# A change to a kernel

A Trainium2 kernel in raw Bass. Each change is traced through the code before it is run; then its result is given, and at the end why.

## The inputs

From the reference program:

~~~python
kernel_name = 'mk_flamingo_gated_d4_seqx_r4_7c7bfb'
~~~

The reference program's inputs, by name, type and shape:

~~~text
x: float32 [4, 512, 256]
ctx_1024: float32 [4, 1024, 256]
mask_BxSxS2_bf1: bool [4, 512, 1024]
g_xattn: float32 [4]
g_ffn: float32 [4]
L0_xattn_wq: float32 [256, 256]
L0_xattn_bq: float32 [256]
L0_xattn_wk: float32 [256, 256]
L0_xattn_bk: float32 [256]
L0_xattn_wv: float32 [256, 256]
L0_xattn_bv: float32 [256]
L0_xattn_wo: float32 [256, 256]
L0_xattn_bo: float32 [256]
L0_ffn_w1: float32 [1024, 256]
L0_ffn_b1: float32 [1024]
L0_ffn_w2: float32 [256, 1024]
L0_ffn_b2: float32 [256]
L1_xattn_Wq: float32 [16, 256, 16]
L1_xattn_bq: float32 [16, 16]
L1_xattn_Wk: float32 [16, 256, 16]
L1_xattn_bk: float32 [16, 16]
L1_xattn_Wv: float32 [16, 256, 16]
L1_xattn_bv: float32 [16, 16]
L1_xattn_Wo: float32 [256, 256]
L1_xattn_bo: float32 [256]
L1_ffn_kernel: bfloat16 [256, 256]
L1_ffn_input_scale: float32 [1]
L1_ffn_kernel_scale: float32 [1]
L1_ffn_bias: bfloat16 [256]
L2_xattn_W: float32 [256, 256]
L2_xattn_b: float32 [256]
L2_ffn_W_r: float32 [256, 256]
L2_ffn_W_k: float32 [256, 256]
L2_ffn_W_v: float32 [256, 256]
L2_ffn_mu_r: float32 [256]
L2_ffn_mu_k: float32 [256]
L3_xattn_Wq: float32 [256, 256]
L3_xattn_bq: float32 [256]
L3_xattn_Wk: float32 [256, 256]
L3_xattn_bk: float32 [256]
L3_xattn_Wv: float32 [256, 256]
L3_xattn_bv: float32 [256]
L3_xattn_Wo: float32 [256, 256]
L3_xattn_bo: float32 [256]
L3_ffn_Wqkv: float32 [6, 256, 3072]
L3_ffn_q_scale: float32 [6, 64]
L3_ffn_k_scale: float32 [6, 64]
L3_ffn_Wo: float32 [6, 1024, 256]
L3_ffn_ln_g: float32 [6, 256]
L3_ffn_ln_b: float32 [6, 256]
L3_ffn_W1: float32 [6, 256, 1364]
L3_ffn_b1: float32 [6, 1364]
L3_ffn_W2: float32 [6, 682, 256]
L3_ffn_b2: float32 [6, 256]
~~~

## The kernel

This version passes the check below. Parts that the changes do not touch are left out, as marked.

~~~python
from contextlib import ExitStack
import numpy as np
import concourse.bass as bass
from concourse import mybir
ALU = mybir.AluOpType
ACT = mybir.ActivationFunctionType
AX = mybir.AxisListType
F32 = mybir.dt.float32
F32R = mybir.dt.float32r
BF16 = mybir.dt.bfloat16
FP8 = mybir.dt.float8e4
U8 = mybir.dt.uint8
I32 = mybir.dt.int32
P = 128
B, S, S2, D = 4, 512, 1024, 256
C = D // P
H = 16
HD = D // H
QT = S // P
KT = S2 // P
G4 = H // 4
FF0 = 1024 // P
PAD = 8
ROW = PAD + S
EPS = 1e-5
MASKED = -1e30
PIECE = S // 4
PAIRS = [(0, 0), (0, 1), (0, 2), (1, 0), (1, 1), (2, 0)]
STACK = len(PAIRS) * HD
DEPTH, LHD, WIN = 6, 64, 64
INNER = H * LHD
HID = int(D * 4 * 2 / 3)
HT = -(-HID // P)
VECS = {}
# ... lines 35 to 44 left out
N_VECS = _n
def bc(ap, axis, n):
    dims = [list(d) for d in ap.ap]
    return bass.AP(ap.tensor, ap.offset, dims[:axis] + [[0, n]] + dims[axis:])
class Order:
    def __init__(self, parts):
        self.parts, self.count, self.nth, self.place, self.now = list(parts), {}, {}, {}, 0
        for i, (stage, u) in enumerate(self.parts):
            assert (stage, u) not in self.nth, (stage, u)
            self.count[stage] = self.count.get(stage, 0) + 1
            self.nth[stage, u] = self.count[stage]
            self.place[stage, u] = i
    def walk(self):
        for self.now, (stage, u) in enumerate(self.parts):
            yield stage, u
    def at(self, stage, u):
        assert self.place[stage, u] <= self.now, (stage, u, self.parts[self.now])
        return self.nth[stage, u]
def plan(order, slots, opens, closes):
    free, held, got, turns = [(s, None) for s in slots], {}, {}, {}
    for p in order.parts:
        for key in opens(p):
            slot, before = free.pop(0)
            turns[slot] = turns.get(slot, 0) + 1
            got[key] = (slot, before, turns[slot])
            held[key] = slot
        for key, signal in closes(p):
            free.append((held.pop(key), (signal, order.nth[p])))
    assert not held, held
    return got
class Waiting:
    def __init__(self, engine):
        self.engine, self.met = engine, {}
    def wait_ge(self, sem, value):
        if self.met.get(sem.name, 0) < value:
            self.engine.wait_ge(sem, value)
            self.met[sem.name] = value
class Steps:
    def __init__(self, waits, sem):
        self.waits, self.sem, self.n = waits, sem, 0
    def __call__(self, instruction):
        self.n += 1
        instruction.then_inc(self.sem, 1)
    def join(self):
        self.waits.wait_ge(self.sem, self.n)
LAG = 20
UNITS = [(L, b) for L in (0, 1, 3) for b in range(B)]
GROUPS = [(L, b, g) for L, b in UNITS for g in range(G4)]
JOBS = [(kind, m, n) for m in range(C) for kind, n in (("q", 0), ("k", 0), ("k", 1))]
MEANS = [(0, 2), (1, 3), (4, 5, 6, 7)]
def first_order():
    turn = {}
    def put(t, *parts):
        turn.setdefault(t, []).extend(parts)
# ... lines 99 to 102 left out
    for n, (L, b) in enumerate(UNITS):
# ... lines 104 to 114 left out
            put(t + LAG + 18, ("T", (L, b, g)))
            put(t + LAG + 19, ("sf", (L, b, g)))
            for i in range(QT):
                put(t + LAG + 20 + i, ("R", (L, b, g, i)))
        for k in range(KT // 2):
            put(64 * n + LAG - 9 + 4 * k if n else -1, ("va", (L, b, k)))
        for m, t in ((0, 73), (1, 75 if n + 1 == len(UNITS) else 81)):
            put(64 * n + LAG + t, ("wo", (L, b, m)))
            put(64 * n + LAG + t + 1, ("wa", (L, b, m)))
        if L == 1:
            put(64 * n - 16, ("ml", (b, 0)), ("ml", (b, 1)))
            for i in range(4):
                put(64 * n - 2 + i, ("mc", (b, i)), ("ml", (b, i + 2)))
                put(64 * n + LAG - 12 + 4 * i, ("mc", (b, 4 + i)), *([("ml", (b, 6 + i))] if i < 2 else []))
    def norm(L, b):
        return [[("ln0", (L, b))], [("ln1", (L, b))], [("lq", (L, b))], [("ln2", (L, b))], [("ln3", (L, b))]]
    def project(L, b):
        u = (L, b)
        out = list(zip((0, 2, 6, 7, 8, 10), [[("cx", u)]] + norm(L, b)))
        for j in range(7):
            out.append((12 + 2 * j, [("pj", (L, b, j))] * (j < 6) + [("pk", (L, b, j - 1))] * (j > 0)))
        return out
    def spread(items):
        return [(j * 62 // max(len(items), 30), x) for j, x in enumerate(items)]
    def forward0(b):
        return spread(norm("f0", b) + [[("f0a", (b, i)), ("f0a", (b, i + 1))] for i in range(0, FF0, 2)]
                      + [[], [("f0b", (b, 0))], [("fz", (b, 0)), ("f0b", (b, 1))], [("fz", (b, 1))]])
    def last_norm(b):
        return [[("kp", b)]] + norm("n", b) + [[("cp", b)]]
    def middle(b):
        steps = lambda stage, keys, at: [(t, [(stage, k)]) for t, k in zip(at, keys)]
# ... lines 146 to 150 left out
        out += norm_at("x2", (17, 18, 20, 21))
        out += steps("ep", [(b, m, n) for m in range(C) for n in range(3)], (22, 24, 25, 26, 27, 28))
        tiles = [(b, qt) for qt in range(QT)]
        out += steps("s2", tiles, (29, 33, 37, 41)) + steps("sx", tiles, (30, 34, 38, 42)) + steps("s3", tiles, (31, 35, 39, 43))
        out += steps("t2", tiles, (32, 36, 40, 44)) + steps("v2", tiles, (35, 39, 43, 45))
        out += norm_at("f2", (46, 48, 50, 51)) + [(52, [("mw", b)]), (53, [("mx", b)])]
        out += steps("k2", [(b, m) for m in range(C)], (55, 56)) + steps("kq", [(b, m) for m in range(C)], (56, 57))
        out += steps("r2", [(b, m) for m in range(C)], (57, 58)) + steps("rx", [(b, m) for m in range(C)], (58, 59))
        out += steps("rr", [(b, m, i) for m in range(C) for i in range(2)], (60, 61, 62, 63)) + steps("r3", [(b, m) for m in range(C)], (61, 63))
        return sorted(out, key=lambda x: x[0])
    loads = {2: [("wl", "L1_o")], 6: [("wl", "L3_o")]}
    signs = [[("bA", 0), ("bA", 2)], [("bA", 1), ("bA", 3)], [("bP", 0)], [("bA", 4), ("bA", 5)], [("bP", 1)], [("bA", 6), ("bA", 7)], [], [("bP", 2)]]
    signs += [x for i in (0, 2, 1, 3, 4, 5, 6, 7) for x in ([], [("bS", i)])]
    fill = {0: spread(signs), 2: forward0(0), 3: forward0(1), 4: forward0(2), 5: forward0(3),
            6: middle(0), 7: middle(1), 8: middle(2), 9: middle(3), 10: spread(last_norm(0)), 11: spread(last_norm(1))}
# ... lines 166 to 178 left out
        turns += [(64 * n + j, x) for j, x in fill.get(n, [])]
        turns.append((64 * n + 63, loads.get(n, [])))
    turns += [(64 * 11 + LAG + 24 + j, x) for j, x in enumerate(last_norm(2))]
    turns += [(64 * 12 + LAG + 20, x) for x in last_norm(3)]
    for t, x in turns:
        put(t, *x)
    for t in turn:
        turn[t].sort(key=lambda p: p[0] != "sx")
    return Order(p for t in sorted(turn) for p in turn[t])
def first_part(nc, a, at, s):
    tensor, vector, scalar, gpsimd, sync = nc.tensor, nc.vector, nc.scalar, nc.gpsimd, nc.sync
    PE, V, A, G, SP = at.PE, at.V, at.A, at.G, at.SP
    X, gates, vec, sm, psum, tokens = at.X, at.gates, at.vec, at.sm, at.psum, at.tokens
    ident, ident_b, ones_mean = at.ident, at.ident_b, at.ones_mean
    order = first_order()
    S_ = {name: s(name) for name in (
# ... lines 195 to 206 left out
    with ExitStack() as p1:
        def psb(name, shape, dt=F32):
            return p1.enter_context(nc.sbuf_tensor(name, shape, dt))
        w_att = psb("w_att", [P, 7 * D])
        w_o = psb("w_o", [P, 2, G4 * D])
        arena = psb("arena", [P, 8704])
# ... lines 213 to 215 left out
        cx = psb("ctx", [P, C, S2])
        xn = psb("xn", [P, C, ROW])
# ... lines 218 to 233 left out
        q_dram = {u: nc.dram_tensor(f"q_parts{u[0]}{u[1]}", [D, 3, S], BF16).ap() for u in UNITS}
        k_dram = {u: nc.dram_tensor(f"k_parts{u[0]}{u[1]}", [D, 3, S2], BF16).ap() for u in UNITS}
        w_ff = arena[:, 0:4096]
        hidden = arena[:, 4096:8192].rearrange("p (k n) -> p k n", k=FF0)
# ... lines 238 to 252 left out
        w1 = w_ff[:, 0:FF0 * D].rearrange("p (c n) -> p c n", c=C)
        w2 = w_ff[:, FF0 * D:2 * FF0 * D].rearrange("p (k n) -> p k n", k=FF0)
        wq, wk, wv = (w_att[:, i * 2 * D:(i + 1) * 2 * D].rearrange("p (c n) -> p c n", c=C) for i in range(3))
        wo = {L: w_o[:, i, :].rearrange("p (g n) -> p g n", g=G4) for L, i in ((0, 0), (1, 1), (3, 0))}
        wt = l2_att[:, :].rearrange("p (c n) -> p c n", c=C)
        kst = [st[:, 0:2 * S2].bitcast(BF16).rearrange("p (h n) -> p h n", h=4) for st in stacks]
        qst = [st[:, 2 * S2:3 * S2].bitcast(BF16).rearrange("p (h n) -> p h n", h=4) for st in stacks]
        CLOSES = {"ln1": "ln1_dve", "ln2": "ln2_dve", "ln3": "ln3_dve", "pj": "pj_f", "va": "va_dve", "sh": "sh_dve", "wo": "wo_act", "bP": "bP_act",
                  "f0a": "f0a_act", "f0b": "f0b_act", "m1": "m1_dve", "ep": "ep_act", "v2": "v2_dve", "k2": "k2_dve", "r2": "r2_dve",
                  "r3": "r3_dve"}
        PAIRED = {"M": "M_dve", "E": "E_act", "s2": "s2_act", "t2": "t2_act"}
        def leaves(p, table):
            return [(p, table[p[0]])] if p[0] in table else []
        def takes(p, table):
            return [p] if p[0] in table else []
        def work_opens(p):
            stage, u = p
            names = {"ln0": [("ln", u, 0)], "lq": [("ln", u, 1)], "pj": [("f", u)], "r2": [("sg", u)]}
            return names.get(stage, [])
        def work_closes(p):
            stage, u = p
            names = {"ln2": [(("ln", u, i), "ln2_pe") for i in range(2)], "pk": [(("f", u), "pk_pool")],
                     "r3": [(("sg", u), "r3_dve")]}
            return names.get(stage, [])
        one = plan(order, (6, 7),
                   lambda p: takes(p, CLOSES) + ([("acc", p[1][:3])] if p[0] == "PV" and p[1][3] == 0 else []),
                   lambda p: leaves(p, CLOSES) + ([(("acc", p[1]), "T_act")] if p[0] == "T" else []))
        two = plan(order, (0, 2, 4), lambda p: takes(p, PAIRED), lambda p: leaves(p, PAIRED))
        works = plan(order, range(3), work_opens, work_closes)
        def bank(key):
            return psum[:, one[key][0], :]
        def pair(key):
            return psum[:, two[key][0]:two[key][0] + 2, :]
        def buf(key):
            return work[:, works[key][0], :]
        def left(got, key, waits):
            before = got[key][1]
            if before:
                waits.wait_ge(S_[before[0]], before[1])
        at_ = order.at
        norms = [u for stage, u in order.parts if stage == "ln1"]
        def norm_left(L, b):
            if L in (0, 1, 3):
                return "pj_pe", "pj", (L, b, 3)
            return {"f0": ("f0a_pe", "f0a", (b, FF0 - 1)), "f1": ("q1_dve", "q1", (b, 1)), "x2": ("ep_pe", "ep", (b, 1, 2)),
                    "f2": ("mx_dve", "mx", b), "n": ("cp_dve", "cp", b)}[L]
        def x_after(L, b):
            return {0: None, "f0": ("wo_dve", "wo", (0, b, 1)), 1: ("f0b_dve", "f0b", (b, 1)), "f1": ("wo_dve", "wo", (1, b, 1)),
                    "x2": ("m1_dve", "m1", (b, 1)), "f2": ("v2_dve", "v2", (b, QT - 1)), 3: ("r3_dve", "r3", (b, 1)),
                    "n": ("wo_dve", "wo", (3, b, 1))}[L]
        group_of = {u: n for n, u in enumerate(GROUPS)}
        unit_of = {u: n for n, u in enumerate(UNITS)}
        STACK_DMAS = 16 * (2 * len(PAIRS) + 1)
        tile_of = lambda u: at_("E", u) - 1
        def ctx_tokens(n, of=cx):
            return [of[:, c, n * S:(n + 1) * S] for c in range(C)]
        def tensor_program():
            for stage, u in order.walk():
# ... lines 311 to 329 left out
                elif stage == "pj":
# ... lines 331 to 334 left out
                    if kind == "k":
                        PE.wait_ge(S_["cx_in"], 16 * C * at_("cx", (L, b)))
                    left(one, ("pj", u), PE)
                    w, src = (wq, [xn[:, c, PAD:ROW] for c in range(C)]) if kind == "q" else (wk, ctx_tokens(n))
# ... lines 339 to 409 left out
                        ins = tensor.matmul(bank(("bP", u))[:, 0:n], ones_mean[:, :], part, start=i == 0, stop=i == len(chunks) - 1)
                    ins.then_inc(S_["bP_pe"], 1)
                elif stage == "f0a":
                    b, i = u
                    PE.wait_ge(S_["bS_pool"], 8)
                    PE.wait_ge(S_["ln3_dve"], at_("ln3", ("f0", b)))
                    left(one, ("f0a", u), PE)
                    for c in range(C):
                        ins = tensor.matmul(bank(("f0a", u)), w1[:, c, i * P:(i + 1) * P], xn[:, c, PAD:ROW], start=c == 0, stop=c == C - 1)
                    ins.then_inc(S_["f0a_pe"], 1)
                elif stage == "f0b":
                    b, m = u
                    PE.wait_ge(S_["f0a_act"], at_("f0a", (b, FF0 - 1)))
                    left(one, ("f0b", u), PE)
                    for k in range(FF0):
                        ins = tensor.matmul(bank(("f0b", u)), w2[:, k, m * P:(m + 1) * P], hidden[:, k, :], start=k == 0, stop=k == FF0 - 1)
# ... lines 426 to 432 left out
                        ins = tensor.matmul(bank(("m1", u)), w_ffb[:, c, m * P:(m + 1) * P], xq[:, c, :], start=c == 0, stop=c == C - 1)
# ... lines 434 to 442 left out
                        ins = tensor.matmul(bank(("ep", u)), wt[:, c, m * P:(m + 1) * P], src[c], start=c == 0, stop=c == C - 1)
                    ins.then_inc(S_["ep_pe"], 1)
                elif stage == "s2":
                    b, qt = u
                    PE.wait_ge(S_["ep_act"], at_("ep", (b, 1, 2)))
                    left(two, ("s2", u), PE)
                    for n in range(2):
# ... lines 450 to 467 left out
                            ins = tensor.matmul(bank(("v2", u))[:, m * P:(m + 1) * P], ctok[:, kt, m * P:(m + 1) * P],
                                                pt2[:, kt // 4, kt % 4 * P:(kt % 4 + 1) * P], start=kt == 0, stop=kt == KT - 1)
                    ins.then_inc(S_["v2_pe"], 1)
                elif stage == "k2":
                    b, m = u
                    PE.wait_ge(S_["l2ff_in"], 16)
                    PE.wait_ge(S_["mx_dve"], at_("mx", b))
                    left(one, ("k2", u), PE)
                    for c in range(C):
                        ins = tensor.matmul(bank(("k2", u)), w3[:, 1, c, m * P:(m + 1) * P], mixed[:, 2 + c, :], start=c == 0, stop=c == C - 1)
                    ins.then_inc(S_["k2_pe"], 1)
                elif stage == "r2":
                    b, m = u
                    left(one, ("r2", u), PE)
                    for c in range(C):
                        ins = tensor.matmul(bank(("r2", u)), w3[:, 0, c, m * P:(m + 1) * P], mixed[:, c, :], start=c == 0, stop=c == C - 1)
                    ins.then_inc(S_["r2_pe"], 1)
                elif stage == "r3":
                    b, m = u
                    PE.wait_ge(S_["k2_act"], at_("k2", (b, 1)))
                    left(one, ("r3", u), PE)
                    for c in range(C):
                        ins = tensor.matmul(bank(("r3", u)), w3[:, 2, c, m * P:(m + 1) * P], kact[:, c, :], start=c == 0, stop=c == C - 1)
# ... lines 491 to 516 left out
        def vector_program():
# ... lines 518 to 521 left out
            for stage, u in order.walk():
# ... lines 523 to 540 left out
                elif stage == "va":
                    L, b, k2 = u
                    n = unit_of[L, b]
                    if n:
                        V.wait_ge(S_["PV_pe"], at_("PV", UNITS[n - 1] + (3, 2 * k2 + 1)))
                    V.wait_ge(S_["va_pe"], at_("va", u))
                    for k in range(2):
# ... lines 548 to 654 left out
                    step(vector.tensor_scalar(yq[:, 0:S], bank(("m1", u)), sm("s_both"), None, ALU.mult))
# ... lines 656 to 676 left out
                        ins = vector.scalar_tensor_tensor(out=xs, in0=bank(("v2", u))[:, m * P:(m + 1) * P], scalar=gates[:, 2:3], in1=xs,
                                                          op0=ALU.mult, op1=ALU.add)
# ... lines 679 to 686 left out
                elif stage == "mx":
                    b = u
                    step.join()
                    for i, mu in enumerate(("mu_r", "mu_k")):
                        for c in range(C):
                            dst = mixed[:, 2 * i + c, :]
                            ins = vector.scalar_tensor_tensor(out=dst, in0=xn[:, c, PAD:ROW], scalar=vec(mu, c), in1=dst,
                                                              op0=ALU.mult, op1=ALU.add)
                    ins.then_inc(S_["mx_dve"], 1)
                elif stage == "k2":
                    b, m = u
                    V.wait_ge(S_["k2_pe"], at_("k2", u))
                    vector.tensor_scalar(kact[:, m, :], bank(("k2", u)), 0.0, None, ALU.max).then_inc(S_["k2_dve"], 1)
                elif stage == "r2":
                    V.wait_ge(S_["r2_pe"], at_("r2", u))
                    left(works, ("sg", u), V)
                    vector.tensor_scalar(buf(("sg", u)), bank(("r2", u)), -80.0, None, ALU.max).then_inc(S_["r2_dve"], 1)
                elif stage == "rr":
                    b, m, i = u
                    piece = buf(("sg", (b, m)))[:, i * S // 2:(i + 1) * S // 2]
                    V.wait_ge(S_["r2_act"], at_("r2", (b, m)))
                    step(vector.tensor_scalar(piece, piece, 1.0, None, ALU.add))
                    step.join()
                    step(vector.reciprocal(piece, piece))
                elif stage == "r3":
                    b, m = u
                    sg = buf(("sg", u))
                    step.join()
                    V.wait_ge(S_["r3_pe"], at_("r3", u))
                    step(vector.tensor_tensor(sg, bank(("r3", u)), sg, ALU.mult))
                    step.join()
# ... lines 718 to 726 left out
        def scalar_program():
            for stage, u in order.walk():
# ... lines 729 to 734 left out
                elif stage == "pj":
# ... lines 736 to 741 left out
                    f = buf(("f", u))
                    scalar.activation(f, bank(("pj", u)), ACT.Identity, bias=bias, scale=scale).then_inc(S_["pj_f"], 1)
                    A.wait_ge(S_["pj_f"], at_("pj", u))
                    if i > 2:
# ... lines 746 to 751 left out
                elif stage == "E":
                    i = tile_of(u)
                    A.wait_ge(S_["E_pe"], at_("E", u))
                    if i > 5:
                        A.wait_ge(S_["PV_pe"], (i - 6) // 2 + 1)
                    scalar.activation(probs[:, i % 6, :, :], pair(("E", u)), ACT.Exp).then_inc(S_["E_act"], 1)
                elif stage == "T":
                    L, b, g = u
                    n = group_of[u]
                    A.wait_ge(S_["PV_pe"], at_("PV", (L, b, g, KT - 1)))
                    if n > 3:
                        A.wait_ge(S_["wo_pe"], at_("wo", UNITS[n // 4 - 1] + (1,)))
                    scalar.activation(outs[:, g, :], bank(("acc", (L, b, g))), ACT.Copy).then_inc(S_["T_act"], 1)
                elif stage == "wo":
# ... lines 766 to 780 left out
                    scalar.activation(magnitudes[:, sign_at(u), :], ff_slot(u), ACT.Sign).then_inc(S_["bS_act"], 1)
                elif stage == "f0a":
                    b, i = u
                    A.wait_ge(S_["f0a_pe"], at_("f0a", u))
                    if b:
                        A.wait_ge(S_["f0b_pe"], at_("f0b", (b - 1, 1)))
                    scalar.activation(hidden[:, i, :], bank(("f0a", u)), ACT.Gelu, bias=vec("L0_b1", i)).then_inc(S_["f0a_act"], 1)
                elif stage == "f0b":
                    b, m = u
                    A.wait_ge(S_["f0b_pe"], at_("f0b", u))
                    added_left(A)
                    scalar.activation(added[:, :], bank(("f0b", u)), ACT.Identity, bias=sm("L0_gb2", m),
                                      scale=gates[:, 4:5]).then_inc(S_["f0b_act"], 1)
                elif stage == "ep":
                    b, m, n = u
                    A.wait_ge(S_["ep_pe"], at_("ep", u))
                    A.wait_ge(S_["f0b_pe"], 2 * B)
                    if b:
                        A.wait_ge(S_["r3_pe"], at_("r3", (b - 1, 1)))
                    dst = ex[:, m, :] if n == 2 else eo[:, m, n * S:(n + 1) * S]
                    scalar.activation(dst, bank(("ep", u)), ACT.Identity, bias=vec("L2_b", m)).then_inc(S_["ep_act"], 1)
                elif stage == "sx":
                    b, qt = u
                    A.wait_ge(S_["s2_dve"], at_("s2", u))
                    if qt:
                        A.wait_ge(S_["t2_pe"], at_("t2", (b, qt - 1)))
                    scalar.activation(pr2, pair(("s2", u)), ACT.Exp, bias=stat2[:, 0:1], accum_out=stat2[:, 1:2]).then_inc(S_["s2_act"], 1)
                elif stage == "t2":
                    b, qt = u
                    A.wait_ge(S_["t2_pe"], at_("t2", u))
                    if qt:
                        A.wait_ge(S_["v2_pe"], at_("v2", (b, qt - 1)))
                    scalar.activation(pt2, pair(("t2", u)), ACT.Copy).then_inc(S_["t2_act"], 1)
                elif stage == "kq":
                    b, m = u
                    A.wait_ge(S_["k2_dve"], at_("k2", u))
                    scalar.activation(kact[:, m, :], kact[:, m, :], ACT.Square).then_inc(S_["k2_act"], 1)
                elif stage == "rx":
                    A.wait_ge(S_["r2_dve"], at_("r2", u))
                    scalar.activation(buf(("sg", u)), buf(("sg", u)), ACT.Exp, scale=-1.0).then_inc(S_["r2_act"], 1)
        def added_left(waits):
            i = order.now
            for st, u in reversed(order.parts[:i]):
                if st in ("wo", "f0b"):
                    waits.wait_ge(S_[st + "_dve"], at_(st, u))
                    break
# ... lines 827 to 875 left out
        def sync_program():
            for stage, u in order.walk():
                if stage == "wl":
                    if u in ("L0_att", "L1_att", "L3_att"):
                        L = int(u[1])
# ... lines 881 to 887 left out
                    elif u in ("L0_o", "L1_o", "L3_o"):
                        L = int(u[1])
# ... lines 890 to 951 left out
                elif stage == "xl":
                    b = u
                    if b:
                        SP.wait_ge(S_["v2_pe"], at_("v2", (b - 1, QT - 1)))
                    SP.wait_ge(S_["q1_dve"], at_("q1", (b, 1)))
                    SP.wait_ge(S_["m1_dve"], at_("m1", (b, 1)))
                    for c in range(C):
                        sync.dma_start(cx2[:, c, :], a["ctxT"][c * P:(c + 1) * P, b, :]).then_inc(S_["cx2_in"], 16)
                elif stage == "xt":
                    b = u
                    if b:
                        SP.wait_ge(S_["v2_pe"], at_("v2", (b - 1, QT - 1)))
                    SP.wait_ge(S_["q1_dve"], at_("q1", (b, 1)))
                    sync.dma_start(ctok, a["ctx"][b].rearrange("(t p) n -> p t n", p=P)).then_inc(S_["ctok_in"], 16)
# ... lines 966 to 975 left out
QW = C * 3 * 4 * LHD
FW = C * 2 * HT * P + HT * D
COLS = 3 * 4 * LHD
STAGED = 512
HALF = LHD // 2
def weights_of(d, g, b):
    return d, 1 if b >= B // 2 and g < 2 else 0, g
def last_order():
    turn = {}
    def put(t, *parts):
        turn.setdefault(t, []).extend(parts)
    def load(t, step, name, chunks):
        for n, j in enumerate(chunks):
            put(t + n * step, ("lq", name + (j,)))
# ... lines 990 to 1003 left out
        for stage, lag in (("qkv", 0), ("rot", 1), ("tr", 3), ("sc", 4), ("ex", 4), ("pt", 5), ("pv", 6), ("ot", 7)):
            for tt in range(QT):
                put(4 * n + tt + lag, (stage, (d, g, b, tt)))
        put(4 * n + 11, ("wo", (d, g, b)))
    for d in range(DEPTH):
        for b in range(B):
            r = 64 * d + 32 * (b // 2) + 37 + 14 * (b % 2)
            norm = [r - 1, r, r + 1, r + 2, r + 3, r + 4]
            if (d, b) == (DEPTH - 1, B - 1):
                r -= 6
                norm = [r - 3, r - 2, r - 1, r, r + 4, r + 4]
            for t, stage in zip(norm, ("fo", "fa", "fb", "fy", "fc", "fd")):
                put(t, (stage, (d, b)))
            for i in range(HT):
                put(r + 5 + 3 * (i // 2), ("fh", (d, b, i)))
                put(r + 6 + 3 * (i // 2), ("fg", (d, b, i)))
            for m in range(C):
                put(r + 13 + m, ("fw", (d, b, m)), ("fx", (d, b, m)))
# ... lines 1022 to 1027 left out
def last_part(nc, a, at, s):
    tensor, vector, scalar, gpsimd, sync = nc.tensor, nc.vector, nc.scalar, nc.gpsimd, nc.sync
    PE, V, A, G, SP = at.PE, at.V, at.A, at.G, at.SP
    vec, sm, psum, tokens = at.vec, at.sm, at.psum, at.tokens
    ident, ident_b, ones_mean = at.ident, at.ident_b, at.ones_mean
    order = last_order()
    S_ = {name: s(name) for name in (
# ... lines 1035 to 1039 left out
    with ExitStack() as p2:
        def psb(name, shape, dt=F32):
            return p2.enter_context(nc.sbuf_tensor(name, shape, dt))
# ... lines 1043 to 1065 left out
        ONE = {"qkv": 2, "tr": 1, "pt": 1, "pv": 1, "ot": 1, "wo": 2, "fa": 1, "fb": 1, "fy": 1, "fh": 2, "fw": 1}
        LEAVES = {"qkv": ("sq_act", "qkv_act"), "tr": ("tr_act",), "pt": ("pt_act",), "pv": ("pv_dve",), "ot": ("ot_dve",), "wo": ("add_dve", "add_dve"),
                  "fa": ("fa_dve",), "fb": ("fb_dve",), "fy": ("fy_dve",)}
        ELSEWHERE = {"fh": [("fh", 0, "fh_act")], "fg": [("fh", 1, "fg_dve")], "fx": [("fw", 0, "fx_dve")]}
        def rest(stage, u):
            return stage in ("fh", "fg") and u[2] == HT - 1
        def banks_taken(p):
            return [p + (i,) for i in range(ONE.get(p[0], 0)) if i or not rest(*p)]
        def banks_left(p):
            return ([(p + (i,), sem) for i, sem in enumerate(LEAVES.get(p[0], ()))]
                    + [((st, p[1], i), sem) for st, i, sem in ELSEWHERE.get(p[0], []) if i or not rest(*p)])
        one = plan(order, (2, 3, 4, 5, 6, 7), banks_taken, banks_left)
        two = plan(order, (0,), lambda p: [p[1]] if p[0] == "sc" else [], lambda p: [(p[1], "ex_act")] if p[0] == "ex" else [])
        def use(slots, opens, closes):
            return plan(order, range(slots),
                        lambda p: [(k, p[1][:n]) for st, n, end, ks in opens if p[0] == st and p[1][n:] in end for k in ks],
                        lambda p: [((k, p[1][:n]), sem) for st, n, end, ks, sem in closes if p[0] == st and p[1][n:] in end for k in ks])
        any_ = [()]
# ... lines 1084 to 1092 left out
                      lambda p: [(p[1], "pv_pe")] if p[0] == "pv" else [])
        qry_at = use(1, [("tr", 4, any_, ["q"])], [("sc", 4, any_, ["q"], "sc_pe")])
        prob_at = use(2, [("ex", 4, any_, ["p"])], [("pt", 4, any_, ["p"], "pt_pe")])
        turn_at = use(2, [("pt", 4, any_, ["t"])], [("pv", 4, any_, ["t"], "pv_pe")])
        out_at = use(2, [("pv", 4, any_, ["o"])], [("ot", 4, any_, ["o"], "ot_pe")])
        work_at = use(9, [("qkv", 4, any_, ["sq", "t1", "t2"]), ("fh", 3, any_, ["g"]), ("fo", 2, any_, ["n0"]),
                          ("fa", 2, any_, ["n1", "c0", "c1"])],
                      [("rot", 4, any_, ["sq"], "rot_dve"), ("rot", 4, any_, ["t2"], "rot_pool"), ("tr", 4, any_, ["t1"], "tr_pe"),
                       ("fg", 3, any_, ["g"], "fg_pool"), ("fb", 2, any_, ["n0", "n1"], "fb_pe"), ("fd", 2, any_, ["c0", "c1"], "fc_dve")])
        stat_at = use(6, [("qkv", 4, any_, ["norm"])], [("ex", 4, any_, ["norm"], "ex_act")])
        soft_at = use(4, [("sc", 4, any_, ["soft"])], [("pv", 4, any_, ["soft"], "pv_dve")])
        stage_at = plan(order, range(2), lambda p: [p] if p[0] == "lq" else [], lambda p: [(p, "lq_pool")] if p[0] == "lq" else [])
        at_ = order.at
        def left(got, key, waits):
            before = got[key][1]
            if before:
                waits.wait_ge(S_[before[0]], before[1])
        def bank(key):
            return psum[:, one[key][0], :]
        def buf(*key):
            return work[:, work_at[key][0], :]
        def stat(name, u):
            return stats[:, stat_at[name, u][0], :]
        def loaded(key, j):
            return at_("lq", key + (j,))
        def chunk(u):
            kind, j = u[0], u[-1]
            if kind == "f":
                to = [w[:, j * STAGED:(j + 1) * STAGED] for w in (w12_hi, w12_lo)]
                return a["w12"][u[1]][:, j * STAGED:(j + 1) * STAGED], to
            src = a["quads"][u[1], u[3]]
            if kind == "q":
                to = [w[:, wqkv_at[u[1:4]][0], j * STAGED:(j + 1) * STAGED] for w in (wqkv_hi, wqkv_lo)]
                return src[:, j * STAGED:(j + 1) * STAGED], to
            return src[:, QW:QW + 2 * D], [w[:, wout_at[u[1:4]][0], :] for w in (wout_hi, wout_lo)]
        def three(ps, wh, wl, xh, xl, first, last, moving_weights=False):
            pairs = [(xh, wh), (xh, wl), (xl, wh)] if moving_weights else [(wh, xh), (wh, xl), (wl, xh)]
            for n, (l, r) in enumerate(pairs):
                ins = tensor.matmul(ps, l, r, start=first and n == 0, stop=last and n == 2)
            return ins
        def rows(i):
            return min(P, HID - i * P)
        def tok(tt):
            return slice(tt * P, (tt + 1) * P)
# ... lines 1137 to 1139 left out
        def scores(u):
            b0 = two[u][0]
            return psum[:, b0:b0 + 2, 0:2 * P].rearrange("p e (j n) -> p e j n", j=2)
        def soft(u):
            return small_stats[:, soft_at["soft", u][0], :]
        def window_keys(n, e, pair, w):
            even, odd = (w // 2, 4 + w // 2) if w % 2 == 0 else (w // 2, 5 + w // 2)
            part = keys[64 * e:64 * e + 64, n, pair, even * WIN:(even + 1) * WIN]
            dims = [list(d) for d in part.ap]
            return bass.AP(part.tensor, part.offset, [dims[0], [(odd - even) * WIN, 2], [1, WIN]])
        def with_one(ap, lo=0, hi=P):
            return ap[lo:hi, :, 0:LHD]
# ... lines 1152 to 1231 left out
                    tensor.matmul(bank(("fa", u, 0)), ones_mean[:, :], buf("n0", u), start=True, stop=True).then_inc(S_["fa_pe"], 1)
# ... lines 1233 to 1236 left out
                        ins = tensor.matmul(bank(("fb", u, 0))[:, tt:tt + 1], buf("n0", u)[:, tok(tt)], ones_mean[:, 0:1], start=True, stop=True)
# ... lines 1238 to 1244 left out
                        ins = tensor.transpose(bank(("fy", u, 0))[:, tok(tt)], row, ident[:, :])
# ... lines 1246 to 1268 left out
        def vector_program():
# ... lines 1270 to 1273 left out
            for stage, u in order.walk():
# ... lines 1275 to 1349 left out
                        ins = vector.tensor_tensor(buf(f"c{c}", u), tokens(b, c, c), bank(("fa", u, 0)), ALU.subtract)
# ... lines 1351 to 1353 left out
                    vector.tensor_scalar(ln_stats[:, 0, :], bank(("fb", u, 0))[:, 0:QT], EPS, None, ALU.add).then_inc(S_["fb_dve"], 1)
# ... lines 1355 to 1358 left out
                        ins = vector.scalar_tensor_tensor(out=xc, in0=xc, scalar=vec(f"ln_g{u[0]}", c), in1=bank(("fy", u, 0)),
                                                          op0=ALU.mult, op1=ALU.mult)
                    ins.then_inc(S_["fy_dve"], 1)
                elif stage == "fd":
                    d, b = u
                    V.wait_ge(S_["fc_act"], at_("fc", u))
                    for c in range(C):
                        ins = vector.scalar_tensor_tensor(out=xn_lo[:, c, :], in0=buf(f"c{c}", u), scalar=vec(f"ln_b{d}", c),
# ... lines 1367 to 1391 left out
        def scalar_program():
            for stage, u in order.walk():
# ... lines 1394 to 1443 left out
                elif stage == "ot":
                    d, g, b, tt = u
                    A.wait_ge(S_["ot_pe"], at_("ot", u))
                    if tt == 0 and (d, g, b) != (0, 0, 0):
                        A.wait_ge(S_["add_pe"], order.nth["wo", u[:3]] - 1)
                    scalar.activation(att_hi[:, :, tok(tt)], wide(bank(("ot", u, 0))[:, 0:2 * P]), ACT.Copy).then_inc(S_["ot_act"], 1)
                elif stage == "fa":
                    A.wait_ge(S_["fa_dve"], at_("fa", u))
                    left(work_at, ("n1", u), A)
                    for c in range(C):
                        ins = scalar.activation(buf(f"n{c}", u), buf(f"c{c}", u), ACT.Square)
                    ins.then_inc(S_["fa_act"], 1)
                elif stage == "fc":
                    d, b = u
                    A.wait_ge(S_["fy_dve"], at_("fy", u))
                    if order.nth["fc", u] > 1:
                        A.wait_ge(S_["fh_pe"], HT * (order.nth["fc", u] - 1))
                    for c in range(C):
                        ins = scalar.activation(xn_hi[:, c, :], buf(f"c{c}", u), ACT.Identity, bias=vec(f"ln_b{d}", c))
                    ins.then_inc(S_["fc_act"], 1)
                elif stage == "fh":
# ... lines 1465 to 1472 left out
                    gate = bank(("fh", u, 1 if rest(stage, u) else 0))[lo:lo + r, :]
                    scalar.activation(buf("g", u)[0:r, :], gate, ACT.Gelu, bias=vec(f"b1g{d}", i)[lo:lo + r, :]).then_inc(S_["fh_act"], 1)
        def gpsimd_program():
            pool_step = at.pool_step
            G.wait_ge(S_["zeroed"], 1)
            for stage, u in order.walk():
# ... lines 1479 to 1498 left out
                    gpsimd.tensor_tensor(k, k, bc(st[:, 12:16], 2, LHD), ALU.mult).then_inc(S_["rot_pool"], 1)
                elif stage == "fo":
                    d, b = u
                    G.wait_ge(S_["add_dve"], at_("wo", (d, 3 if b < B // 2 else 0, b)))
                    left(work_at, ("n0", u), G)
                    gpsimd.tensor_tensor(buf("n0", u), tokens(b, 0, 0), tokens(b, 1, 1), ALU.add).then_inc(S_["fo_pool"], 1)
                elif stage == "fa":
                    G.wait_ge(S_["fa_act"], at_("fa", u))
                    gpsimd.tensor_tensor(buf("n0", u), buf("n0", u), buf("n1", u), ALU.add).then_inc(S_["fa_pool"], 1)
                elif stage == "fb":
                    G.wait_ge(S_["fb_dve"], at_("fb", u))
                    gpsimd.tensor_tensor(ln_stats[:, 1, :], ln_stats[:, 0, :], minus_half[:, 0:QT], ALU.pow).then_inc(S_["fb_pool"], 1)
                elif stage == "fg":
# ... lines 1512 to 1547 left out
def build(nc, a, out):
    ctx = ExitStack()
    with ctx:
        def s(name):
            return ctx.enter_context(nc.semaphore(name))
        def sb(name, shape, dt=F32):
            return ctx.enter_context(nc.sbuf_tensor(name, shape, dt))
        tensor, vector, scalar, gpsimd, sync = nc.tensor, nc.vector, nc.scalar, nc.gpsimd, nc.sync
        at = Shared()
        at.PE, at.V, at.A, at.G, at.SP = (Waiting(e) for e in (tensor, vector, scalar, gpsimd, sync))
        PE, V, A, G, SP = at.PE, at.V, at.A, at.G, at.SP
        at.vector_step, at.pool_step = s("vector_step"), Steps(at.G, s("pool_step"))
        psum = ctx.enter_context(nc.psum_tensor("psum", [P, 8, 512], F32))
        X = sb("x_resid", [P, C, B, ROW])
# ... lines 1562 to 1567 left out
        x_kept = nc.dram_tensor("x_kept", [D, B, S], F32).ap()
        small_at, used = {}, [0]
        def vec(name, i=0):
            return vecs[:, VECS[name] + i:VECS[name] + i + 1]
        def vec2(name):
            return vecs[:, VECS[name]:VECS[name] + 2]
        def new(name, width):
            small_at[name] = used[0]
            used[0] += width
            return small[:, used[0] - width:used[0]]
        def sm(name, i=0):
            return small[:, small_at[name] + i:small_at[name] + i + 1]
        def tokens(b, c, shift=0):
            return X[:, c, b, PAD - shift:ROW - shift]
# ... lines 1582 to 1584 left out
        for c in range(C):
            sync.dma_start(X[:, c, 0, PAD:ROW], a["xT"][c * P:(c + 1) * P, 0, :]).then_inc(x_in, 16)
        A.wait_ge(vecs_in, 32)
        scalar.activation(gates[:, 0:8], vecs[:, VECS["g_x"]:VECS["g_x"] + 8], ACT.Tanh).then_inc(gates_in, 1)
# ... lines 1589 to 1593 left out
        for L, gi in (("L0", 0), ("L1", 1), ("L3", 3)):
# ... lines 1595 to 1605 left out
        at.X, at.gates, at.vec, at.sm, at.psum, at.tokens, at.step = X, gates, vec, sm, psum, tokens, step
# ... lines 1607 to 1611 left out
def _layout(x):
    n = x.shape[0] // P
    return np.ascontiguousarray(x.reshape(n, P, -1).transpose(1, 0, 2).reshape(P, -1))
def lay_out(i):
# ... lines 1616 to 1625 left out
    def att(L, wq, wk, wv, wo):
        wop = np.zeros((H, 32, D), np.float32)
        wop[:, :HD] = wo.reshape(H, HD, D)
        a[L] = np.ascontiguousarray(np.concatenate([_layout(wq), _layout(wk), _layout(wv), _layout(wop.reshape(H * 32, D))], 1))
# ... lines 1630 to 1645 left out
    for L in ("L0", "L1", "L3"):
# ... lines 1647 to 1676 left out
    a["band"] = np.ascontiguousarray(np.tile(tiles.transpose(2, 0, 1, 3), (2, 1, 1, 1))).astype(bf16)
# ... lines 1678 to 1682 left out
    w1 = np.zeros((DEPTH, D, HT, 2, P), np.float32)
# ... lines 1684 to 1692 left out
def kernel(**inputs):
    import concourse.bacc as _bacc
    from concourse.bass_utils import run_bass_kernel_spmd as _run
    nc = _bacc.Bacc("TRN2", target_bir_lowering=False, num_devices=1)
    arrays = {f"in_{k}": v for k, v in lay_out(inputs).items()}
    aps = {k[3:]: nc.dram_tensor(k, v.shape, mybir.dt.from_np(v.dtype), kind="ExternalInput").ap() for k, v in arrays.items()}
    out = nc.dram_tensor("out_xT", (D, B, S), F32, kind="ExternalOutput").ap()
    build(nc, aps, out)
    r = _run(nc, [arrays], core_ids=[0])
    return np.ascontiguousarray(r.results[0]["out_xT"].transpose(1, 2, 0))
~~~

## The check

Each version is built for the chip and then run in the instruction-level simulator with its race detector on. The run must end, and the outputs must be finite and agree with the reference within bounds. A version can fail by a data race, a semaphore race, a deadlock, NaN or inf, wrong values, a read of memory that it has not written, or a refusal by the build. The simulator fills memory that was never written with NaN and refuses most reads of bytes that still belong to an earlier tile.

## Change 1, to the kernel above

~~~diff
--- before.py
+++ after.py
@@ -118,7 +118,7 @@
                 put(t + LAG + 20 + i, ("R", (L, b, g, i)))
         for k in range(KT // 2):
             put(64 * n + LAG - 9 + 4 * k if n else -1, ("va", (L, b, k)))
-        for m, t in ((0, 73), (1, 75 if n + 1 == len(UNITS) else 81)):
+        for m, t in ((0, 73 if n + 1 == len(UNITS) else 75), (1, 75 if n + 1 == len(UNITS) else 81)):
             put(64 * n + LAG + t, ("wo", (L, b, m)))
             put(64 * n + LAG + t + 1, ("wa", (L, b, m)))
         if L == 1:
@@ -130,7 +130,7 @@
         return [[("ln0", (L, b))], [("ln1", (L, b))], [("lq", (L, b))], [("ln2", (L, b))], [("ln3", (L, b))]]
     def project(L, b):
         u = (L, b)
-        out = list(zip((0, 2, 6, 7, 8, 10), [[("cx", u)]] + norm(L, b)))
+        out = list(zip((0, 2, 5, 6, 8, 10), [[("cx", u)]] + norm(L, b)))
         for j in range(7):
             out.append((12 + 2 * j, [("pj", (L, b, j))] * (j < 6) + [("pk", (L, b, j - 1))] * (j > 0)))
         return out
@@ -154,9 +154,9 @@
         out += steps("s2", tiles, (29, 33, 37, 41)) + steps("sx", tiles, (30, 34, 38, 42)) + steps("s3", tiles, (31, 35, 39, 43))
         out += steps("t2", tiles, (32, 36, 40, 44)) + steps("v2", tiles, (35, 39, 43, 45))
         out += norm_at("f2", (46, 48, 50, 51)) + [(52, [("mw", b)]), (53, [("mx", b)])]
-        out += steps("k2", [(b, m) for m in range(C)], (55, 56)) + steps("kq", [(b, m) for m in range(C)], (56, 57))
-        out += steps("r2", [(b, m) for m in range(C)], (57, 58)) + steps("rx", [(b, m) for m in range(C)], (58, 59))
-        out += steps("rr", [(b, m, i) for m in range(C) for i in range(2)], (60, 61, 62, 63)) + steps("r3", [(b, m) for m in range(C)], (61, 63))
+        out += steps("r2", [(b, m) for m in range(C)], (54, 55)) + steps("rx", [(b, m) for m in range(C)], (55, 56))
+        out += steps("k2", [(b, m) for m in range(C)], (56, 57)) + steps("kq", [(b, m) for m in range(C)], (57, 58))
+        out += steps("rr", [(b, m, i) for m in range(C) for i in range(2)], (57, 58, 60, 61)) + steps("r3", [(b, m) for m in range(C)], (59, 62))
         return sorted(out, key=lambda x: x[0])
     loads = {2: [("wl", "L1_o")], 6: [("wl", "L3_o")]}
     signs = [[("bA", 0), ("bA", 2)], [("bA", 1), ("bA", 3)], [("bP", 0)], [("bA", 4), ("bA", 5)], [("bP", 1)], [("bA", 6), ("bA", 7)], [], [("bP", 2)]]
@@ -182,8 +182,6 @@
     turns += [(64 * 12 + LAG + 20, x) for x in last_norm(3)]
     for t, x in turns:
         put(t, *x)
-    for t in turn:
-        turn[t].sort(key=lambda p: p[0] != "sx")
     return Order(p for t in sorted(turn) for p in turn[t])
 def first_part(nc, a, at, s):
     tensor, vector, scalar, gpsimd, sync = nc.tensor, nc.vector, nc.scalar, nc.gpsimd, nc.sync
@@ -258,7 +256,7 @@
         kst = [st[:, 0:2 * S2].bitcast(BF16).rearrange("p (h n) -> p h n", h=4) for st in stacks]
         qst = [st[:, 2 * S2:3 * S2].bitcast(BF16).rearrange("p (h n) -> p h n", h=4) for st in stacks]
         CLOSES = {"ln1": "ln1_dve", "ln2": "ln2_dve", "ln3": "ln3_dve", "pj": "pj_f", "va": "va_dve", "sh": "sh_dve", "wo": "wo_act", "bP": "bP_act",
-                  "f0a": "f0a_act", "f0b": "f0b_act", "m1": "m1_dve", "ep": "ep_act", "v2": "v2_dve", "k2": "k2_dve", "r2": "r2_dve",
+                  "f0b": "f0b_act", "m1": "m1_dve", "ep": "ep_act", "v2": "v2_dve", "k2": "k2_dve", "r2": "r2_dve",
                   "r3": "r3_dve"}
         PAIRED = {"M": "M_dve", "E": "E_act", "s2": "s2_act", "t2": "t2_act"}
         def leaves(p, table):
@@ -277,7 +275,9 @@
         one = plan(order, (6, 7),
                    lambda p: takes(p, CLOSES) + ([("acc", p[1][:3])] if p[0] == "PV" and p[1][3] == 0 else []),
                    lambda p: leaves(p, CLOSES) + ([(("acc", p[1]), "T_act")] if p[0] == "T" else []))
-        two = plan(order, (0, 2, 4), lambda p: takes(p, PAIRED), lambda p: leaves(p, PAIRED))
+        two = plan(order, (0, 2, 4),
+                   lambda p: takes(p, PAIRED) + ([p] if p[0] == "f0a" and p[1][1] % 2 == 0 else []),
+                   lambda p: leaves(p, PAIRED) + ([(("f0a", (p[1][0], p[1][1] - 1)), "f0a_act")] if p[0] == "f0a" and p[1][1] % 2 else []))
         works = plan(order, range(3), work_opens, work_closes)
         def bank(key):
             return psum[:, one[key][0], :]
@@ -413,9 +413,10 @@
                     b, i = u
                     PE.wait_ge(S_["bS_pool"], 8)
                     PE.wait_ge(S_["ln3_dve"], at_("ln3", ("f0", b)))
-                    left(one, ("f0a", u), PE)
-                    for c in range(C):
-                        ins = tensor.matmul(bank(("f0a", u)), w1[:, c, i * P:(i + 1) * P], xn[:, c, PAD:ROW], start=c == 0, stop=c == C - 1)
+                    if i % 2 == 0:
+                        left(two, ("f0a", u), PE)
+                    for c in range(C):
+                        ins = tensor.matmul(pair(("f0a", (b, i - i % 2)))[:, i % 2, :], w1[:, c, i * P:(i + 1) * P], xn[:, c, PAD:ROW], start=c == 0, stop=c == C - 1)
                     ins.then_inc(S_["f0a_pe"], 1)
                 elif stage == "f0b":
                     b, m = u
@@ -784,7 +785,7 @@
                     A.wait_ge(S_["f0a_pe"], at_("f0a", u))
                     if b:
                         A.wait_ge(S_["f0b_pe"], at_("f0b", (b - 1, 1)))
-                    scalar.activation(hidden[:, i, :], bank(("f0a", u)), ACT.Gelu, bias=vec("L0_b1", i)).then_inc(S_["f0a_act"], 1)
+                    scalar.activation(hidden[:, i, :], pair(("f0a", (b, i - i % 2)))[:, i % 2, :], ACT.Gelu, bias=vec("L0_b1", i)).then_inc(S_["f0a_act"], 1)
                 elif stage == "f0b":
                     b, m = u
                     A.wait_ge(S_["f0b_pe"], at_("f0b", u))
@@ -1007,12 +1008,12 @@
         put(4 * n + 11, ("wo", (d, g, b)))
     for d in range(DEPTH):
         for b in range(B):
-            r = 64 * d + 32 * (b // 2) + 37 + 14 * (b % 2)
-            norm = [r - 1, r, r + 1, r + 2, r + 3, r + 4]
+            r = 64 * d + 32 * (b // 2) + 38 + 13 * (b % 2)
+            norm = [r - 2, r - 1, r, r + 1, r + 2, r + 3, r + 4]
             if (d, b) == (DEPTH - 1, B - 1):
                 r -= 6
-                norm = [r - 3, r - 2, r - 1, r, r + 4, r + 4]
-            for t, stage in zip(norm, ("fo", "fa", "fb", "fy", "fc", "fd")):
+                norm = [r - 3, r - 2, r - 2, r - 1, r, r + 4, r + 4]
+            for t, stage in zip(norm, ("fo", "fa", "fq", "fb", "fy", "fc", "fd")):
                 put(t, (stage, (d, b)))
             for i in range(HT):
                 put(r + 5 + 3 * (i // 2), ("fh", (d, b, i)))
@@ -1096,7 +1097,7 @@
         turn_at = use(2, [("pt", 4, any_, ["t"])], [("pv", 4, any_, ["t"], "pv_pe")])
         out_at = use(2, [("pv", 4, any_, ["o"])], [("ot", 4, any_, ["o"], "ot_pe")])
         work_at = use(9, [("qkv", 4, any_, ["sq", "t1", "t2"]), ("fh", 3, any_, ["g"]), ("fo", 2, any_, ["n0"]),
-                          ("fa", 2, any_, ["n1", "c0", "c1"])],
+                          ("fa", 2, any_, ["c0", "c1"]), ("fq", 2, any_, ["n1"])],
                       [("rot", 4, any_, ["sq"], "rot_dve"), ("rot", 4, any_, ["t2"], "rot_pool"), ("tr", 4, any_, ["t1"], "tr_pe"),
                        ("fg", 3, any_, ["g"], "fg_pool"), ("fb", 2, any_, ["n0", "n1"], "fb_pe"), ("fd", 2, any_, ["c0", "c1"], "fc_dve")])
         stat_at = use(6, [("qkv", 4, any_, ["norm"])], [("ex", 4, any_, ["norm"], "ex_act")])
@@ -1447,7 +1448,7 @@
                     if tt == 0 and (d, g, b) != (0, 0, 0):
                         A.wait_ge(S_["add_pe"], order.nth["wo", u[:3]] - 1)
                     scalar.activation(att_hi[:, :, tok(tt)], wide(bank(("ot", u, 0))[:, 0:2 * P]), ACT.Copy).then_inc(S_["ot_act"], 1)
-                elif stage == "fa":
+                elif stage == "fq":
                     A.wait_ge(S_["fa_dve"], at_("fa", u))
                     left(work_at, ("n1", u), A)
                     for c in range(C):
@@ -1502,7 +1503,7 @@
                     G.wait_ge(S_["add_dve"], at_("wo", (d, 3 if b < B // 2 else 0, b)))
                     left(work_at, ("n0", u), G)
                     gpsimd.tensor_tensor(buf("n0", u), tokens(b, 0, 0), tokens(b, 1, 1), ALU.add).then_inc(S_["fo_pool"], 1)
-                elif stage == "fa":
+                elif stage == "fq":
                     G.wait_ge(S_["fa_act"], at_("fa", u))
                     gpsimd.tensor_tensor(buf("n0", u), buf("n0", u), buf("n1", u), ALU.add).then_inc(S_["fa_pool"], 1)
                 elif stage == "fb":
~~~

### Trace

1. The diff, in order.
 - `wo` m=0 goes from offset 73 to 75 for all units but the last, and its `wa` from 74 to 76. It touches `added` and one bank of slots 6, 7.
 - `project`: `ln1` goes 6→5 and `lq` 7→6. It touches the `ln` work buffers and slots 6, 7.
 - `middle`: `r2` goes from (57,58) to (54,55), `rx` to (55,56), `k2` from (55,56) to (56,57), `kq` to (57,58), `rr` to (57,58,60,61), `r3` to (59,62). It touches `mixed`, `w3`, `kact` and the `sg` work buffers.
 - The sort that put `sx` first in a turn is dropped.
 - `f0a` leaves plan `one` and enters plan `two` as an even/odd pair. The PE write and ACT read now address banks 0 to 5.
 - `last_order`: `r` is now 38+13*(b%2), and a new stage `fq` sits between `fa` and `fb`. `n1` opens at `fq`, and the ACT and Pool branches of `fa` are renamed.

2. `wo`. For a unit n below 11, m=0 falls at 64n+95 with `wa` at 64n+96, and m=1 at 64n+101. In terms of block n+1 these are 31, 32 and 37. `forward0` has 13 items, spread at 2j: `f0b` at 20 and 22, `fz` at 22 and 24. Could a `wo`/`wa` pair straddle an `f0b`/`fz` pair and close a cycle through `added_left`? 31 and 32 lie beyond 24, so it cannot. `added_left` finds the previous user from the order itself. The last unit keeps 73 and 75.

3. `project`. Local turns are `cx` 0, `ln0` 2, `ln1` 5, `lq` 6, `ln2` 8, `ln3` 10, and `pj` from 12. The sequence of stages is unchanged. The second `ln` buffer is held one turn longer. The placement of `project` in the block is in the lines left out, so the three-slot count cannot be completed. Nothing printed makes it overflow.

4. The `f0a` pair plan. `forward0` puts `("f0a",(b,i))` and `("f0a",(b,i+1))` in one list. For i=0 the even part takes a slot from `(0,2,4)` under key `("f0a",(b,0))`. The odd part i=1 closes `(b,0)` with `("f0a_act", nth of (b,1))`. `M`, `E`, `s2` and `t2` each take and leave within one part, so at most two slots are held. i=2 and 3, and i=6 and 7, work alike, and `held` ends empty.

5. PE and ACT on the pair. PE writes `pair(("f0a",(b,i-i%2)))[:, i%2, :]`, for instance bank 2 for even and bank 3 for odd. ACT reads the even bank while PE fills the odd one. The Trainium skill's PSUM page puts collisions at bank × quadrant, so these are apart. The next taker waits for `f0a_act` at the odd part's count, and ACT's strict FIFO with `then_inc` on each activation puts the even read before it. Each matmul output is 512 fp32, one bank, and starts with `start=c == 0`. This closes on `left(two, ("f0a", u), PE)`.

6. `r2` and `k2` swapped. The PE branch of `k2` reads:
 `PE.wait_ge(S_["l2ff_in"], 16)`
 `PE.wait_ge(S_["mx_dve"], at_("mx", b))`
 and then `left(one, ("k2", u), PE)`. The PE branch of `r2` is printed whole: `b, m = u`, `left(one, ("r2", u), PE)`, then matmuls of `w3[:, 0, c, ...]` with `mixed[:, c, :]`. It has no wait on either semaphore.
 Before the change, `k2` (55,56) preceded `r2` (57,58) on the same PE queue, so `r2` inherited both waits. Now `r2` (b,0) is at 54 and (b,1) at 55, while `k2` is at 56.

7. What orders the write of `mixed`? V at `mx` (turn 53) writes `dst = mixed[:, 2 * i + c, :]` for i=0 and 1, so `mixed[:, 0, :]` and `mixed[:, 1, :]` are among its outputs. Its one signal is `ins.then_inc(S_["mx_dve"], 1)` on the last of four instructions. For b=0 the value is 1, for b=3 it is 4. PE's previous `mx_dve` wait before `r2` of b is the one in `k2` of b-1, with value b. For b=0 there is none in the printed code.

8. Could `left(one, ("r2", u), PE)` supply the order by accident? It waits for the signal of the previous holder of slot 6 or 7. Printed holders before `r2` at 54 include `ln1`, `ln2` and `ln3` of `f2`, ending at 51, before `mx`. They signal `ln*_dve` ahead of `mx` in V's queue. The `acc` slot leaves by `T_act`, an ACT signal, and ACT's `T` waits only on PE. `f0a` no longer uses these slots. Only a V-signalled part falling between 53 and 54, such as `sh` or `M`, could imply `mx` finished. Their turns are in lines left out. None of the printed waits provides it for every b.

9. Does the same gap affect `w3`? The `l2ff_in` DMA fills weights for this block, and the printed wait for it is only in `k2`. The first `r2` (b=0) reads `w3[:, 0]` before that. Whether hidden PE stages such as `m1` already wait on `l2ff_in` is not shown. This is a second possible race, weaker than the one on `mixed`.

10. The rest of `middle`. `rx` at 55 and 56 follows `r2_dve`. `rr` (b,0,0) at 57 waits for `r2_act` of (b,0), from `rx` at 55. `r3` (b,0) at 59 waits for `k2_act` at `k2` (b,1), placed at 57 with `kq` at 58, so the `at` assertion holds and no cycle forms. Both `rr` pieces of m=0 (57, 58) precede `r3` at 59. The second pair (60, 61) precedes 62. Two `sg` buffers are held from 55 to 59, after `f2`'s `ln` buffers should be free.

11. Sort removal. `sx` at 30, 34, 38, 42 still follows `s2` at 29, 33, 37, 41. Waits are computed from the new order, so the counts move with it.

12. `fq`. For b even, `fo` is at r-2=36, as before. For odd b it is 49 rather than 50. The last `r` is 83-6=77 in both versions. ACT at `fq` waits for `fa_dve`, and `n1` opens there by the new `("fq", 2, any_, ["n1"])`. Pool at `fq` waits `fa_act` at `at_("fa", u)`, whose counts match because `fa` and `fq` run in the same unit order. `n0` and `n1` still leave at `fb`. The nine-slot count for `work_at` depends on lines left out.

13. Weighing. The pair plan, `fq` and `wo` moves hold as far as printed. The fault met first is `r2` on PE reading `mixed` with no wait on `mx_dve`, one turn after V is given the writes. V's writes and PE's reads are on independent engines, so the access is unordered on the printed code, and the race detector should name it. Stale values would be the consequence, but the race comes first. The forecast is a data race on `mixed`, with `w3` as a second candidate.

Verdict before the run: it fails with a data race (chance of passing: 5 in 100).

### Result

The version failed with a data race.

~~~text
RaceCondition: Single-core race (core 0)
READ(arena) without proper synchronization with prior op WRITE(arena) which is DVE instruction #1099, but this READ is only synchronized with DVE instructions through #1098.
Prior Instruction I-10732 : DVE TensorScalarPtr wait:S[ln3_dve]>=15 out=[dt.float32@arena_set+1536:[[8704, 128], [1, 512]]] in=[dt.float32@xn_set+7:[[1040, 128], [1, 512]], dt.float32@small_set+14:[[64, 128], [1, 1]]] op0=AluOpType.mult reverse0=False op1=AluOpType.bypass reverse1=False apply_transpose=False is_tensor_scalar_addr=False is_scalar_tensor_tensor=False is_tensor_tensor_scan=False negate_second_output=False  update:S[vector_step]++1
Current Instruction I-4877 :  PE Matmult wait:S[ln3_dve]>=15 out=[dt.float32@psum_set+3584:[[4096, 128], [1, 512]]] in=[dt.float32@arena_set+1536:[[8704, 128], [1, 512]], dt.float32@arena_set:[[8704, 128], [1, 128]]] start_tensor_calc=True stop_tensor_calc=False tile_size=(128, 128) tile_position=(0, 0) 
~~~

## Trying a fix

Steps 6 to 9 found it: PE's `r2` waits for neither `mx_dve` nor `l2ff_in`. The Matmult reads `mixed[:, 0, :]` at arena+1536 and `w3` at arena+0; DVE #1099, likely from `mw`, writes arena+1536, while PE's knowledge ends at #1098.

~~~diff
--- before.py
+++ after.py
@@ -480,4 +480,6 @@
                 elif stage == "r2":
                     b, m = u
+                    PE.wait_ge(S_["l2ff_in"], 16)
+                    PE.wait_ge(S_["mx_dve"], at_("mx", b))
                     left(one, ("r2", u), PE)
                     for c in range(C):
~~~

`mx_dve` comes from DVE's last write of `mixed`, and `mx` stands at turn 53, before `r2` at 54, so the wait is reachable. The `l2ff_in` wait covers `w3` too. `k2` keeps its waits, already met by then. No buffer or count changes. The remaining risk is a second fault hidden behind this one: left-out waits that assumed `r2` was the last reader of `mixed`, or the new `fq` stage in the last part. Chance of passing: 84 in 100.

The patched version passed the check.

The run confirms that the added waits clear the race and that no further fault shows in the simulator; the patched version was not run on a chip. The patch cures the fault and keeps the new order of `r2` and `k2`. It gives up only the unordered start of `r2` before `mx` ends. The `l2ff_in` wait was not tested alone, so its need is not proven. That the writer is `mw` is a guess at left-out lines. The lines that place `mixed` and `w3` in `arena` are left out too, so those two names are read off the reported Matmult's operands; the passing patch agrees with them.

## Why change 1 failed

The rule that decides the case comes from the message and the Trainium skill's overview: engines run in parallel and only semaphores order them. Before the change, `k2` at turns 55 and 56 stood ahead of `r2` on the PE queue, and its wait for `mx_dve` protected both. `mx` begins with `step.join()`, so its signal also covers the earlier DVE steps. A chip could be harmed: PE could read unfinished `mixed`.

The trace in hindsight. The verdict before the run was right. Steps 6 to 8 decided it: the `r2` branch without a wait, the lost inheritance from `k2`, and the `ln*_dve` signal ahead of the writes. Step 7 quotes only the `mx` writes; the write reported is likely the earlier one of `mw` at turn 52, under the same missing wait.

Step 8's doubt about a hidden V-signalled holder is settled for the reported instance. Step 9's doubt on `w3` stays open: the patched version adds the `l2ff_in` wait together with the other, so its run does not tell whether lines not shown already order that load. Steps 3, 10 and 12 left slot counts open or assumed; the patched version raised no failure there.

To carry over. When a stage is moved ahead of another on the same engine queue, list the waits that the later-placed stage used to make for it, and check that the waits now ahead of the moved stage on that queue, its own and its slot wait included, still order it after every producer of what it reads and after every earlier use of what it overwrites.
